# Macaron transformer block: half-step mixture-of-experts, attention, half-step mixture-of-experts

A Trainium2 kernel in Tile, and a series of changes to it. Each change is traced through the code, then its result is given.

The kernel keeps all 2048 token rows in `xs` and adds three residual parts to them: a routed feed-forward with a shared expert at weight one half, a 16-head attention, and the same feed-forward again. `routing` picks four of 64 experts per token, keeps each expert's 32 earliest tokens in `top`, and writes normalized rows, weights and destinations to `xw_d`; `experts` gathers those rows, runs four experts at a time and scatters into `z_d`, which `combine` adds back. Most dense products outside the routed experts split each operand into a high and a low float32r part and issue three matmuls. Python generators are interleaved by `weave` and by the background list `bg`, and only the tensor engine follows a manual order, during attention. Tile supplies all semaphores and gives each tile a slot of its tag at its first write, once an earlier tile's accessors are done.

## The inputs

The reference program's inputs, by name, type and shape:

~~~text
L0_attn_x: float32 [4, 512, 256]
L0_attn_wq_codes: float32 [256, 2048]
L0_attn_wq_scales: float32 [8, 2048]
L0_attn_bq: float32 [2048]
L0_attn_wk_codes: float32 [256, 2048]
L0_attn_wk_scales: float32 [8, 2048]
L0_attn_bk: float32 [2048]
L0_attn_wv_codes: float32 [256, 2048]
L0_attn_wv_scales: float32 [8, 2048]
L0_attn_bv: float32 [2048]
L0_attn_wo_codes: float32 [2048, 256]
L0_attn_wo_scales: float32 [64, 256]
L0_attn_bo: float32 [256]
L0_ffn_router_w: float32 [64, 256]
L0_ffn_router_bias: float32 [64]
L0_ffn_gate_w: float32 [64, 64, 256]
L0_ffn_up_w: float32 [64, 64, 256]
L0_ffn_down_w: float32 [64, 256, 64]
L0_ffn_sh_gate_w: float32 [2, 256, 256]
L0_ffn_sh_up_w: float32 [2, 256, 256]
L0_ffn_sh_down_w: float32 [2, 256, 256]
~~~

## The kernel

This version passes the check below.

~~~python
from contextlib import ExitStack
from itertools import cycle
import concourse.bass as bass
import concourse.tile as tile
from concourse import mybir
from concourse.masks import make_identity
from concourse._compat import with_exitstack
F32 = mybir.dt.float32
FR = mybir.dt.float32r
BF = mybir.dt.bfloat16
U32 = mybir.dt.uint32
AF = mybir.ActivationFunctionType
ALU = mybir.AluOpType
AX = mybir.AxisListType
PSUM = bass.MemoryType.PSUM
DRAM = bass.MemoryType.DRAM
B, S, D = 4, 512, 256
H, HD = 16, 128
N = B * S
NT = N // 128
TB = S // 128
E, K, F, CAP = 64, 4, 64, 32
G = E // 4
NSLOT = E * CAP
XW = D + 2 * E
NEG = -3.0e38
ISQ = 1.0 / (HD ** 0.5)
EPS = 1e-5
XB, HB, WB, PB, TBUF, SH2, WE1, WE2, NSA = 3, 2, 2, 5, 3, 2, 7, 8, 2
@with_exitstack
def macaron_kernel(ctx, tc, x_in, cqk_in, sqk_in, cvo_in, svo_in, bqkv_in, rows_in, rw_in, gu_in, dn_in, sh_in, out):
    nc = tc.nc
    PE, ACT, DVE, POOL = nc.tensor, nc.scalar, nc.vector, nc.gpsimd
    const = ctx.enter_context(tc.tile_pool(name="const", bufs=1))
    common = ctx.enter_context(tc.tile_pool(name="common", bufs=1))
    psum = ctx.enter_context(tc.tile_pool(name="psum", bufs=1, space=PSUM))
    dram = ctx.enter_context(tc.tile_pool(name="dram", bufs=1, space=DRAM))
    NB = dict(pj=3, s=2, pt=2, av=1)
    def bank(tag):
        t = psum.tile([128, 512], F32, name=tag, tag=tag, bufs=NB[tag])
        return t
    def mm3(o, lh, ll, rh, rl, start, stop):
        PE.matmul(o, lhsT=lh, rhs=rh, start=start, stop=False)
        PE.matmul(o, lhsT=lh, rhs=rl, start=False, stop=False)
        PE.matmul(o, lhsT=ll, rhs=rh, start=False, stop=stop)
    xs = const.tile([128, NT, D], F32)
    xv = x_in.rearrange("b (i p) d -> p (b i) d", p=128)
    for t in range(TB):
        (nc.sync if t % 2 == 0 else nc.scalar).dma_start(xs[:, t, :], xv[:, t, :])
    rw = const.tile([128, 2, E], F32)
    nc.scalar.dma_start(rw, rw_in)
    rbias = const.tile([128, E], F32)
    nc.sync.dma_start(rbias, rows_in[0:1, 0:E].partition_broadcast(128))
    bqkv = const.tile([128, 3, H], F32)
    nc.sync.dma_start(bqkv, bqkv_in)
    obias = const.tile([128, D], F32)
    ident = const.tile([128, 128], F32)
    make_identity(nc, ident)
    mhalf = const.tile([128, TB], F32)
    POOL.memset(mhalf, -0.5)
    trif = const.tile([E, E], F32)
    POOL.memset(trif, 1.0)
    POOL.affine_select(out=trif, in_=trif, pattern=[[1, E]], compare_op=ALU.is_gt, fill=0.0, base=0, channel_multiplier=-1)
    rampr = const.tile([E, S], F32)
    POOL.iota(rampr, pattern=[[-1, S]], base=N, channel_multiplier=0, allow_small_or_imprecise_dtypes=True)
    t4 = const.tile([128, NT], F32)
    POOL.iota(t4, pattern=[[K * 128, NT]], base=0, channel_multiplier=K, allow_small_or_imprecise_dtypes=True)
    before = const.tile([E, E], BF)
    POOL.tensor_copy(before, trif)
    identb = const.tile([128, 128], BF)
    POOL.tensor_copy(identb, ident)
    mask4 = const.tile([128, 4], F32)
    POOL.memset(mask4, 1.0)
    POOL.affine_select(out=mask4, in_=mask4, pattern=[[-32, 4]], compare_op=ALU.is_ge, fill=0.0, base=0, channel_multiplier=1)
    POOL.affine_select(out=mask4, in_=mask4, pattern=[[32, 4]], compare_op=ALU.is_ge, fill=0.0, base=31, channel_multiplier=-1)
    shh = const.tile([128, 3072], FR)
    shl = const.tile([128, 3072], FR)
    xw_d = [dram.tile([N + 1, XW], F32, name=f"xw{f}") for f in range(2)]
    z_d = [dram.tile([N * K, D], F32, name=f"z{f}") for f in range(2)]
    wqk_d = dram.tile([H, 128, 1024], F32)
    wvo_d = dram.tile([H // 2, 2, 128, 1024], F32)
    rt = [dict(cnt=None, top=None) for f in range(2)]
    nx = {}
    def layernorm(b, key, ffn, tag="pj", own=None):
        mv = common.tile([128, TB, 2], F32, name="mv", bufs=2)
        rs = common.tile([128, TB], F32, name="rs", bufs=2)
        rstd = common.tile([128, TB], F32, name="rstd", bufs=2)
        for i in range(TB):
            st = common.tile([128, 6], F32, name="st", bufs=2)
            DVE.bn_stats(st, xs[:, b * TB + i, :])
            DVE.bn_aggr(mv[:, i, :], st)
        DVE.tensor_scalar(rs, mv[:, :, 1], EPS, None, ALU.add)
        POOL.tensor_tensor(rstd, rs, mhalf, ALU.pow)
        yield
        xn = common.tile([128, TB, D], F32, name="xn", bufs=2)
        for i in range(TB):
            DVE.tensor_scalar(xn[:, i, :], xs[:, b * TB + i, :], mv[:, i, 0:1], rstd[:, i:i + 1], ALU.subtract, ALU.mult)
        yield
        xh, xl = [own.tile([128, 2, S], FR, name=nm_ + "o") if own is not None else
                  common.tile([128, 2, S], FR, name=nm_, bufs=XB) for nm_ in ("xh", "xl")]
        xf = common.tile([128, 2, S], F32, name="xf", bufs=1) if ffn else None
        for c in range(2):
            p = bank(tag)
            for i in range(TB):
                PE.transpose(p[:, i * 128:(i + 1) * 128], xn[:, i, c * 128:(c + 1) * 128], ident)
            if ffn:
                ACT.copy(xf[:, c, :], p)
            ACT.copy(xh[:, c, :], p)
            if ffn:
                POOL.tensor_tensor(xl[:, c, :], xf[:, c, :], xh[:, c, :].bitcast(F32), ALU.subtract)
            else:
                DVE.tensor_tensor(xl[:, c, :], p, xh[:, c, :].bitcast(F32), ALU.subtract)
            yield
        nx[key] = (xn, xf, xh, xl)
    def routing(f, b, tag="pj"):
        R = rt[f]
        xn, xf, _, _ = nx[f, b]
        nc.sync.dma_start(
            xw_d[f][b * S:(b + 1) * S, 0:D].rearrange("(i p) d -> p i d", p=128), xn)
        lg = bank(tag)
        lg3 = lg[:, 0:TB * E].rearrange("p (i e) -> p i e", e=E)
        for i in range(TB):
            for c in range(2):
                PE.matmul(lg3[:, i, :], lhsT=xf[:, c, i * 128:(i + 1) * 128], rhs=rw[:, c, :],
                          start=c == 0, stop=c == 1)
        lb = common.tile([128, TB, E], F32, name="lb")
        DVE.tensor_tensor(lb, lg3, rbias[:, None, :].to_broadcast([128, TB, E]), ALU.add)
        mx = common.tile([128, TB], F32, name="mx")
        DVE.tensor_reduce(mx, lg3, AX.X, ALU.max)
        ex = common.tile([128, TB, E], F32, name="ex")
        DVE.tensor_tensor(ex, lg3, mx[:, :, None].to_broadcast([128, TB, E]), ALU.subtract)
        yield
        m8 = common.tile([128, TB, 8], F32, name="m8")
        for i in range(TB):
            DVE.max(m8[:, i, :], lb[:, i, :])
        POOL.memset(m8[:, :, K:8], NEG)
        mr = common.tile([128, TB, E], F32, name="mr")
        for i in range(TB):
            DVE.match_replace(mr[:, i, :], m8[:, i, :], lb[:, i, :], -3.3e38)
        sel = common.tile([128, TB, E], BF, name="sel")
        DVE.tensor_tensor(sel, lb, mr, ALU.not_equal)
        yield
        tp = psum.tile([128, 1024], BF, name="selp", tag=tag, bufs=NB[tag])
        for i in range(TB):
            PE.transpose(tp[0:E, i * 128:(i + 1) * 128], sel[:, i, :], identb)
        wk = common.tile([E, CAP + S], F32, name="wk")
        if R["top"] is None:
            POOL.memset(wk[:, 0:CAP], 0.0)
        else:
            DVE.tensor_copy(wk[:, 0:CAP], R["top"])
        DVE.scalar_tensor_tensor(wk[:, CAP:CAP + S], rampr, float(-b * S), tp[0:E, 0:S], ALU.add, ALU.mult)
        selt = common.tile([E, S], BF, name="selt")
        ACT.copy(selt, tp[0:E, 0:S])
        top = common.tile([E, CAP], F32, name="top", bufs=2)
        for r in range(CAP // 8):
            DVE.max(top[:, 8 * r:8 * r + 8], wk)
            if r < CAP // 8 - 1:
                DVE.match_replace(wk, top[:, 8 * r:8 * r + 8], wk, -1.0)
        R["top"] = top
        yield
        wd = common.tile([128, TB, 2, E], F32, name="wd")
        ACT.activation(ex, ex, AF.Exp)
        DVE.tensor_tensor(ex, ex, sel, ALU.mult)
        sm = common.tile([128, TB], F32, name="sm")
        DVE.tensor_reduce(sm, ex, AX.X, ALU.add)
        rsm = common.tile([128, TB], F32, name="rsm")
        DVE.reciprocal(rsm, sm)
        DVE.scalar_tensor_tensor(wd[:, :, 0, :], ex, 0.5, rsm[:, :, None].to_broadcast([128, TB, E]), ALU.mult, ALU.mult)
        kp = bank(tag)
        kp3 = kp[:, 0:TB * E].rearrange("p (i e) -> p i e", e=E)
        for i in range(TB):
            PE.matmul(kp3[:, i, :], lhsT=selt[:, i * 128:(i + 1) * 128], rhs=before, start=True, stop=True)
        DVE.tensor_tensor(wd[:, :, 1, :], kp3, t4[:, b * TB:(b + 1) * TB, None].to_broadcast([128, TB, E]), ALU.add)
        nc.sync.dma_start(
            xw_d[f][b * S:(b + 1) * S, D:XW].rearrange("(i p) e -> p i e", p=128),
            wd.rearrange("p i u e -> p i (u e)"))
        yield
    HS = S // 2
    def shared_ffn(f, b, tags=("pj",), eng=POOL):
        _, _, xh, xl = nx[f, b]
        tg = cycle(tags)
        for half in range(2):
            ts_ = slice(half * HS, half * HS + HS)
            hh = common.tile([128, 4, HS], FR, name="hh", bufs=HB)
            hl = common.tile([128, 4, HS], FR, name="hl", bufs=HB)
            for fc in range(4):
                gp = bank(next(tg))
                for base in (0, 1):
                    o = gp[:, base * HS:base * HS + HS]
                    for c in range(2):
                        sl = slice(base * 1024 + c * 512 + fc * 128, base * 1024 + c * 512 + fc * 128 + 128)
                        mm3(o, shh[:, sl], shl[:, sl], xh[:, c, ts_], xl[:, c, ts_], c == 0, c == 1)
                sg = common.tile([128, HS], F32, name="sg", bufs=2)
                ACT.activation(sg, gp[:, 0:HS], AF.Silu)
                hf = common.tile([128, HS], F32, name="hf", bufs=2)
                DVE.tensor_tensor(hf, sg, gp[:, HS:2 * HS], ALU.mult)
                ACT.copy(hh[:, fc, :], hf)
                eng.tensor_tensor(hl[:, fc, :], hf, hh[:, fc, :].bitcast(F32), ALU.subtract)
                yield
            op = bank(next(tg))
            for i in range(2):
                for fc in range(4):
                    sl = slice(i * 128, (i + 1) * 128)
                    ws = slice(2048 + fc * 256, 2048 + fc * 256 + 256)
                    mm3(op[:, i * D:i * D + D], hh[:, fc, sl], hl[:, fc, sl], shh[:, ws], shl[:, ws], fc == 0, fc == 3)
            t0 = b * TB + half * 2
            xt = xs[:, t0:t0 + 2, :]
            DVE.scalar_tensor_tensor(xt, op.rearrange("p (i d) -> p i d", i=2), 0.5, xt, ALU.mult, ALU.add)
            yield
    ZR = 512
    def clear(f, pool):
        zero = pool.tile([128, D], F32, name="zero")
        POOL.memset(zero, 0.0)
        for q in range(N * K // ZR):
            nc.sync.dma_start(
                z_d[f][q * ZR:(q + 1) * ZR, :].rearrange("(p r) d -> p r d", p=128),
                zero[:, None, :].to_broadcast([128, ZR // 128, D]))
            yield
    def experts(f, pool, wbufs):
        R = rt[f]
        tp = bank("pt")
        PE.transpose(tp[0:CAP, 0:E], R["top"], ident[0:E, 0:E])
        tki = pool.tile([128, G], U32, name="tki")
        tv = tp[0:CAP, 0:E].rearrange("c (g j) -> c j g", j=4)
        tk = pool.tile([128, G], F32, name="tk")
        for j in range(4):
            DVE.tensor_scalar(tk[32 * j:32 * j + 32, :], tv[:, j, :], 0.0, -1.0, ALU.max, ALU.mult)
        DVE.tensor_scalar(tki, tk, float(N), None, ALU.add)
        scat = []
        T = {}
        yield
        def take(g):
            wgu = pool.tile([128, 2, 4, 2 * F], F32, name="wgu", bufs=wbufs)
            nc.sync.dma_start(wgu, gu_in[g])
            if g % 2 == 0:
                wdn = pool.tile([128, 4, D], F32, name="wdn", bufs=(wbufs + 1) // 2)
                nc.sync.dma_start(wdn, dn_in[g // 2])
                T["dn"] = wdn
            wdn = T["dn"]
            xg = pool.tile([128, XW], F32, name="xg", bufs=6)
            POOL.indirect_dma_start(out=xg, out_offset=None, in_=xw_d[f],
                                    in_offset=bass.IndirectOffsetOnAxis(ap=tki[:, g:g + 1], axis=0))
            T[g] = [wgu, wdn, xg]
        def turn(g):
            xg = T[g][2]
            tp = bank("pt")
            for c in range(2):
                PE.transpose(tp[:, c * 128:(c + 1) * 128], xg[:, c * 128:(c + 1) * 128], ident)
            xgt = pool.tile([128, 2, 128], F32, name="xgt", bufs=3)
            ACT.copy(xgt.rearrange("p c s -> p (c s)"), tp[:, 0:256])
            T[g].append(xgt)
        def widen(g):
            wgu, _, xg, xgt = T[g]
            gu = bank("s")
            for c in range(2):
                for j in range(4):
                    PE.matmul(gu[32 * j:32 * j + 32, 0:2 * F], lhsT=xgt[:, c, 32 * j:32 * j + 32],
                              rhs=wgu[:, c, j, :], start=c == 0, stop=c == 1)
            sg = pool.tile([128, F], F32, name="esg", bufs=2)
            ACT.activation(sg, gu[:, 0:F], AF.Silu)
            if g % 2 == 0:
                T["h", g // 2] = pool.tile([128, 2, F], F32, name="eh", bufs=2)
            hi = DVE.tensor_tensor(T["h", g // 2][:, g % 2, :], sg, gu[:, F:2 * F], ALU.mult).ins
            with tc.issue_after(hi):
                wp = pool.tile([128, 2, 4], F32, name="wp", bufs=2)
                xv_ = xg[:, D:XW].rearrange("p (u e) -> p u e", u=2)[:, :, 4 * g:4 * g + 4]
                DVE.tensor_tensor(wp, xv_, mask4[:, None, :].to_broadcast([128, 2, 4]), ALU.mult)
                wsl = pool.tile([128, 2], F32, name="wsl", bufs=5)
                DVE.tensor_reduce(wsl, wp, AX.X, ALU.add)
                dst = pool.tile([128, 1], U32, name="dst", bufs=5)
                DVE.tensor_copy(dst, wsl[:, 1:2])
            T[g] += [wsl, dst]
        def narrow(g):
            _, wdn, _, _, wsl, dst = T.pop(g)
            hb = slice(64 * (g % 2), 64 * (g % 2) + 64)
            if g % 2 == 0:
                hp = bank("av")
                PE.transpose(hp[:, 0:128], T.pop(("h", g // 2)).rearrange("p u f -> p (u f)"), ident)
                ht = pool.tile([128, 128], F32, name="eht", bufs=2)
                ACT.copy(ht, hp[:, 0:128])
                T["ht"] = ht
            ht = T["ht"]
            yp = bank("pt")
            for j in range(4):
                PE.matmul(yp[32 * j:32 * j + 32, 0:D], lhsT=ht[hb, 32 * j:32 * j + 32], rhs=wdn[hb, j, :],
                          start=True, stop=True)
            ys = pool.tile([128, D], F32, name="ys", bufs=4)
            DVE.tensor_scalar(ys, yp[:, 0:D], wsl[:, 0:1], None, ALU.mult)
            ins = POOL.indirect_dma_start(out=z_d[f], out_offset=bass.IndirectOffsetOnAxis(ap=dst, axis=0),
                                          in_=ys, in_offset=None, bounds_check=N * K - 1, oob_is_err=False).ins
            for p in scat:
                tc.declare_no_dep(ins, p, reason="every result has a row of its own")
            scat.append(ins)
        for g in range(G + 6):
            for lag, fn in ((0, take), (3, turn), (4, widen), (6, narrow)):
                if 0 <= g - lag < G:
                    fn(g - lag)
            yield
    def combine(f, b, pool, tag, bufs, store):
        for i in range(TB):
            t = b * TB + i
            gz = pool.tile([128, K, D], F32, name="gz", tag=tag, bufs=bufs)
            nc.sync.dma_start(gz, z_d[f][t * 128 * K:(t + 1) * 128 * K, :].rearrange("(p k) d -> p k d", k=K))
            for k in range(K):
                DVE.tensor_tensor(xs[:, t, :], xs[:, t, :], gz[:, k, :], ALU.add)
            if store:
                nc.sync.dma_start(out[b, i * 128:(i + 1) * 128, :], xs[:, t, :])
            yield
    st_ = {}
    def product(codes, scales, factor=None):
        wc = wpools[0].tile([128, 512], F32, name="wc", bufs=2)
        nc.sync.dma_start(wc, codes)
        ws = wpools[0].tile([128, 512], F32, name="wsc", bufs=2)
        for q in range(4):
            nc.sync.dma_start(ws[32 * q:32 * q + 32, :], scales[q:q + 1, :].partition_broadcast(32))
        if factor is not None:
            POOL.tensor_scalar(ws[:, 0:256], ws[:, 0:256], factor, None, ALU.mult)
        POOL.tensor_tensor(wc, wc, ws, ALU.mult)
        return wc
    def split(w, hi, lo):
        ACT.copy(hi, w)
        POOL.tensor_tensor(lo, w, hi.bitcast(F32), ALU.subtract)
    def head_weights(b, h):
        wqk = wpools[h % 2].tile([128, 2, 2, 256], FR, name="wqk")
        flat = wqk.rearrange("p m u f -> p (m u f)").bitcast(F32)
        if b == 0:
            wc = product(cqk_in[h], sqk_in[h], ISQ)
            split(wc.rearrange("p (m f) -> p m f", m=2), wqk[:, :, 0, :], wqk[:, :, 1, :])
            nc.sync.dma_start(wqk_d[h], flat)
        else:
            nc.sync.dma_start(flat, wqk_d[h])
        st_[b, h, "w"] = wqk
        st_[b, h, "qk"] = [None, None]
    def pair_weights(b, pr):
        t = []
        for m, name in ((0, "wv"), (1, "wo")):
            w = wpools[pr % 2].tile([128, 2, 2, 256], FR, name=name)
            flat = w.rearrange("p u c f -> p (u c f)").bitcast(F32)
            if b == 0:
                wc = product(cvo_in[pr, m], svo_in[pr, m])
                split(wc, w[:, 0].rearrange("p c f -> p (c f)"), w[:, 1].rearrange("p c f -> p (c f)"))
                nc.sync.dma_start(wvo_d[pr, m], flat)
                if m == 1:
                    st_[pr, "wo"] = wc
            else:
                nc.sync.dma_start(flat, wvo_d[pr, m])
            t.append(w)
        st_[b, pr] = t
    def bias_out(pr):
        wc = st_.pop((pr, "wo"))
        bp = bank("pj")
        for h in range(2):
            bvb = common.tile([128, 128], F32, name="bvb", bufs=2)
            DVE.tensor_copy(bvb, bqkv[:, 2, 2 * pr + h:2 * pr + h + 1].to_broadcast([128, 128]))
            PE.matmul(bp[:, 0:D], lhsT=bvb, rhs=wc[:, h * 256:h * 256 + 256], start=h == 0, stop=h == 1)
        DVE.tensor_tensor(obias, obias, bp[:, 0:D], ALU.add)
    def project_v(b, pr, i2):
        _, _, xh, xl = nx["a", b]
        wv = st_[b, pr][0]
        if i2 == 0:
            st_[b, pr] += [at.tile([128, TB, 256], FR, name=nm_, bufs=2) for nm_ in ("vh", "vl")]
        vh, vl = st_[b, pr][2:4]
        p = bank("pj")
        for i in range(2):
            sl = slice((2 * i2 + i) * 128, (2 * i2 + i + 1) * 128)
            for c in range(2):
                mm3(p[:, i * 256:(i + 1) * 256], xh[:, c, sl], xl[:, c, sl],
                    wv[:, 0, c, :], wv[:, 1, c, :], c == 0, c == 1)
        vs = slice(2 * i2, 2 * i2 + 2)
        p3 = p.rearrange("p (i f) -> p i f", i=2)
        ACT.copy(vh[:, vs, :], p3)
        DVE.tensor_tensor(vl[:, vs, :], p3, vh[:, vs, :].bitcast(F32), ALU.subtract)
    def project_qk(b, h, m, at):
        _, _, xh, xl = nx["a", b]
        wqk = st_[b, h, "w"]
        p = bank("pj")
        for c in range(2):
            cs = slice(c * 128, c * 128 + 128)
            mm3(p, wqk[:, m, 0, cs], wqk[:, m, 1, cs], xh[:, c, :], xl[:, c, :], c == 0, c == 1)
        th = at.tile([128, S], FR, name=f"qkh{m}", bufs=2)
        tl = at.tile([128, S], FR, name=f"qkl{m}", bufs=2)
        bias = bqkv[:, m, h:h + 1]
        ACT.activation(th, p, AF.Identity, bias=bias)
        DVE.scalar_tensor_tensor(tl, p, bias, th.bitcast(F32), ALU.add, ALU.subtract)
        st_[b, h, "qk"][m] = (th, tl)
    def scores(u, j, at):
        b, h, hf_ = u
        (qh, ql), (kh, kl) = st_[b, h, "qk"]
        if j == 0:
            st_[u] = dict(p=[], sums=at.tile([128, 2], F32, name="sums", bufs=4),
                          rec=at.tile([128, 2], F32, name="rec", bufs=4))
        i = 2 * hf_ + j
        sl = slice(i * 128, (i + 1) * 128)
        sp = bank("s")
        mm3(sp, qh[:, sl], ql[:, sl], kh, kl, True, True)
        nm = at.tile([128, 1], F32, name="nm", bufs=4)
        DVE.tensor_reduce(nm, sp, AX.X, ALU.max, negate=True)
        p = at.tile([128, S], F32, name="p", bufs=PB)
        ACT.activation(p, sp, AF.Exp, bias=nm, accum_out=st_[u]["sums"][:, j:j + 1])
        st_[u]["p"].append(p)
    def turn_p(u, j, at):
        t = st_[u]
        pt = bank("pt")
        for c in range(2):
            for i in range(2):
                kc = 2 * j + c
                PE.transpose(pt[:, c * 256 + i * 128:c * 256 + (i + 1) * 128],
                             t["p"][i][:, kc * 128:(kc + 1) * 128], ident)
        th = at.tile([128, 2, 256], FR, name="pth", bufs=TBUF)
        tl = at.tile([128, 2, 256], FR, name="ptl", bufs=TBUF)
        pt3 = pt.rearrange("p (c q) -> p c q", c=2)
        ACT.copy(th, pt3)
        DVE.tensor_tensor(tl, pt3, th.bitcast(F32), ALU.subtract)
        t["pt", j] = (th, tl)
        if j == 1:
            DVE.reciprocal(t["rec"], t["sums"])
    def attend(u, j, at):
        b, h, hf_ = u
        t = st_[u]
        hs = slice((h % 2) * 128, (h % 2) * 128 + 128)
        _, _, vh, vl = st_[b, h // 2]
        th, tl = t["pt", j]
        if j == 0:
            t["av"] = bank("av")[:, 0:256]
        for c in range(2):
            kc = 2 * j + c
            mm3(t["av"], vh[:, kc, hs], vl[:, kc, hs], th[:, c, :], tl[:, c, :], kc == 0, kc == TB - 1)
        if j == 1:
            ah = at.tile([128, 256], FR, name="ah", bufs=2)
            al = at.tile([128, 256], FR, name="al", bufs=2)
            ACT.copy(ah, t["av"])
            DVE.tensor_tensor(al, t["av"], ah.bitcast(F32), ALU.subtract)
            t["a"] = (ah, al)
    def project_out(u, j):
        b, h, hf_ = u
        t = st_[u]
        ah, al = t["a"]
        wo = st_[b, h // 2][1]
        sl = slice(j * 128, (j + 1) * 128)
        op = bank("pj")[:, 0:D]
        mm3(op, ah[:, sl], al[:, sl], wo[:, 0, h % 2, :], wo[:, 1, h % 2, :], True, True)
        xt = xs[:, b * TB + 2 * hf_ + j, :]
        DVE.scalar_tensor_tensor(xt, op, t["rec"][:, j:j + 1], xt, ALU.mult, ALU.add)
        if j == 1:
            del st_[u]
    def chain(*gens):
        for g_ in gens:
            yield from g_
    def run(*gens):
        for g_ in gens:
            for _ in g_:
                pass
    def out_bias(b):
        xb = xs[:, b * TB:(b + 1) * TB, :]
        DVE.tensor_tensor(xb, xb, obias[:, None, :].to_broadcast([128, TB, D]), ALU.add)
        yield
    def lazy(fn, *args):
        yield from fn(*args)
    def weave(*gens):
        todo = sorted((((k + 0.5) / n, q) for q, (_, n) in enumerate(gens) for k in range(n)))
        for _, q in todo:
            next(gens[q][0], None)
            yield
        for g_, _ in gens:
            yield from g_
    c0 = ExitStack()
    wpools = [c0.enter_context(tc.tile_pool(name="weights0", bufs=1))]
    c1 = ExitStack()
    p1 = c1.enter_context(tc.tile_pool(name="ffn1", bufs=1))
    zrow = p1.tile([1, XW], F32, name="zrow", tag="xg", bufs=6)
    POOL.memset(zrow[:, 0:D + E], 0.0)
    POOL.memset(zrow[:, D + E:XW], float(N * K))
    shf = []
    for m in range(3):
        t = p1.tile([128, 1024], F32, name="shf", tag="wgu", bufs=WE1)
        nc.sync.dma_start(t, sh_in[:, m * 1024:(m + 1) * 1024])
        shf.append(t)
        if m == 0:
            nc.sync.dma_start(xs[:, TB:2 * TB, :], xv[:, TB:2 * TB, :])
    for b in range(2, B):
        nc.sync.dma_start(xs[:, b * TB:(b + 1) * TB, :], xv[:, b * TB:(b + 1) * TB, :])
    nc.sync.dma_start(obias, rows_in[0:1, E:E + D].partition_broadcast(128))
    for f in range(2):
        nc.sync.dma_start(xw_d[f][N:N + 1, :], zrow)
    def split_shared():
        for m in range(3):
            ms = slice(m * 1024, (m + 1) * 1024)
            ACT.copy(shh[:, ms], shf[m])
            POOL.tensor_tensor(shl[:, ms], shf[m], shh[:, ms].bitcast(F32), ALU.subtract)
            yield
    run(layernorm(0, (0, 0), True, "pt"))
    POOL.tensor_scalar(bqkv[:, 0, :], bqkv[:, 0, :], ISQ, None, ALU.mult)
    lns = chain(*[lazy(layernorm, b, (0, b), True, "pt", p1 if b == 3 else None) for b in range(1, B)])
    run(weave((lns, 4 * (B - 1)), (routing(0, 0, "s"), 4), (split_shared(), 3)))
    main = chain(*[lazy(routing, 0, b, "s") for b in range(1, B)])
    run(weave((main, 4 * (B - 1)), (chain(*[lazy(shared_ffn, 0, b, ("pj", "av", "pj")) for b in range(NSA)]), 10 * NSA),
              (clear(0, p1), 16)))
    run(weave((experts(0, p1, WE1), G + 7), (chain(*[lazy(shared_ffn, 0, b, ("pj",), DVE) for b in range(NSA, B - 1)]), 10 * (B - 1 - NSA))))
    run(combine(0, 0, p1, "wgu", WE1, False))
    head_weights(0, 0)
    pair_weights(0, 0)
    run(layernorm(0, ("a", 0), False, "pt"))
    run(shared_ffn(0, B - 1, ("pj",)))
    c1.close()
    wpools.append(c0.enter_context(tc.tile_pool(name="weights1", bufs=1)))
    c2 = ExitStack()
    at = c2.enter_context(tc.tile_pool(name="attn", bufs=1))
    heads = [(b, h) for b in range(B) for h in range(H)]
    bg = []
    def nsteps(first, last, gen, steps):
        bg.append([first, last, gen, steps, 0])
    for b in range(B):
        nsteps(max(16 * b, 16) - 1, max(16 * b, 16), lazy(out_bias, b), 1)
    nsteps(0, 9, chain(*[lazy(combine, 0, b, common, "gz", 1, False) for b in range(1, B)]), 12)
    nsteps(20, 30, lazy(clear, 1, at), 16)
    for b in range(1, B):
        nsteps(16 * b - 6, 16 * b - 3, lazy(layernorm, b, ("a", b), False), 4)
    for b in range(B - 1):
        e0 = 16 * (b + 1) + 2
        gens = [lazy(layernorm, b, (1, b), True), lazy(routing, 1, b)]
        n = 8
        if b < SH2:
            gens.append(lazy(shared_ffn, 1, b))
            n += 10
        nsteps(e0, e0 + 12, chain(*gens), n)
    def advance(it, frac):
        for e in bg:
            first, last, gen, steps, done = e
            if it < first:
                continue
            want = steps + 1 if it >= last else int((it + frac - first) / (last - first) * steps)
            while e[4] < want:
                e[4] += 1
                try:
                    next(gen)
                except StopIteration:
                    e[4] = 10 ** 9
    L = len(heads)
    units = [(b, h, q) for b, h in heads for q in range(2)]
    def ahead(n, s_):
        if n >= L:
            return
        b, h = heads[n]
        if s_ == 0:
            if n > 0:
                head_weights(b, h)
                if h % 2 == 0:
                    pair_weights(b, h // 2)
        if h % 2 == 0:
            if s_ < 2:
                project_qk(b, h, s_, at)
            else:
                project_v(b, h // 2, s_ - 2)
        elif s_ % 2 == 0:
            project_qk(b, h, s_ // 2, at)
        if b == 0 and h % 2 == 1 and s_ == 1:
            bias_out(h // 2)
    for s_ in range(4):
        ahead(0, s_)
    M = len(units)
    with tc.manual_schedule(engines={mybir.EngineType.PE}):
        for n in range(M + 3):
            for j in range(2):
                if n < M:
                    scores(units[n], j, at)
                if 0 <= n - 1 < M:
                    turn_p(units[n - 1], j, at)
                ahead(n // 2 + 1, 2 * (n % 2) + j)
                q = n - 1 if j == 1 else n - 2
                if 0 <= q < M:
                    attend(units[q], 1 - j, at)
                q = n - 2 if j == 1 else n - 3
                if 0 <= q < M:
                    project_out(units[q], 1 - j)
                advance(n // 2, (2 * (n % 2) + j) / 4)
    for e in bg:
        run(e[2])
    c2.close()
    c0.close()
    with ExitStack() as c3:
        p3 = c3.enter_context(tc.tile_pool(name="ffn2", bufs=1))
        run(layernorm(B - 1, (1, B - 1), True, "pt"), routing(1, B - 1, "s"))
        run(experts(1, p3, WE2))
        for b in range(SH2, B):
            run(shared_ffn(1, b, ("pj",)))
        for b in range(B):
            run(combine(1, b, p3, "wgu", WE2, True))
def kernel(**inputs):
    import numpy as np
    import concourse.bacc as bacc
    from concourse.bass_utils import run_bass_kernel_spmd
    a = {k: np.asarray(v) for k, v in inputs.items()}
    def heads(w):
        return w.reshape(2, -1, 8, 2, 128).transpose(2, 1, 3, 0, 4).reshape(8, -1, 512)
    def pairs(w):
        return w.reshape(2, -1, 8, 256).transpose(2, 1, 0, 3).reshape(8, -1, 512)
    def rows2(w):
        return w.reshape(8, 2, -1, 256).transpose(0, 2, 1, 3).reshape(8, -1, 512)
    def both(x, y):
        return np.stack([x, y], axis=1)
    def by_head(x, y):
        t = both(x, y)
        t = t.reshape(8, 2, -1, 2, 256).transpose(0, 3, 2, 1, 4)
        return t.reshape(16, -1, 512)
    qk = [by_head(*[heads(a[f"L0_attn_w{m}_{k}"]) for m in "qk"]) for k in ("codes", "scales")]
    vo = [both(pairs(a[f"L0_attn_wv_{k}"]), rows2(a[f"L0_attn_wo_{k}"])) for k in ("codes", "scales")]
    bq = np.stack([a[f"L0_attn_b{m}"].reshape(H, HD).T for m in "qkv"], axis=1)
    rows = np.concatenate([a["L0_ffn_router_bias"], a["L0_attn_bo"]])[None, :]
    rw = a["L0_ffn_router_w"].T.reshape(2, 128, E).transpose(1, 0, 2)
    gu = np.stack([a["L0_ffn_gate_w"], a["L0_ffn_up_w"]], axis=1)
    gu = gu.reshape(G, 4, 2, F, 2, 128).transpose(0, 5, 4, 1, 2, 3).reshape(G, 128, 2, 4, 2 * F)
    dn = a["L0_ffn_down_w"].reshape(G // 2, 2, 4, D, F).transpose(0, 1, 4, 2, 3).reshape(G // 2, 128, 4, D)
    def dmaj(w):
        return w.reshape(512, D).T.reshape(2, 128, 512).transpose(1, 0, 2).reshape(128, 1024)
    shd = a["L0_ffn_sh_down_w"].transpose(0, 2, 1).reshape(4, 128, D).transpose(1, 0, 2).reshape(128, 1024)
    sh = np.concatenate([dmaj(a["L0_ffn_sh_gate_w"]), dmaj(a["L0_ffn_sh_up_w"]), shd], axis=1)
    arrays = dict(
        x=a["L0_attn_x"],
        cqk=qk[0], sqk=qk[1], cvo=vo[0], svo=vo[1],
        bqkv=bq, rows=rows, rw=rw, gu=gu, dn=dn, sh=sh,
    )
    nc = bacc.Bacc("TRN2", target_bir_lowering=False, num_devices=1)
    ins, args = {}, []
    for name, v in arrays.items():
        v = np.ascontiguousarray(v)
        ins[f"in_{name}"] = v
        args.append(nc.dram_tensor(f"in_{name}", v.shape, mybir.dt.from_np(v.dtype), kind="ExternalInput").ap())
    args.append(nc.dram_tensor("out_0", (B, S, D), F32, kind="ExternalOutput").ap())
    with tile.TileContext(nc) as tc:
        macaron_kernel(tc, *args)
    r = run_bass_kernel_spmd(nc, [ins], core_ids=[0])
    return r.results[0]["out_0"]
~~~

## The check

Each version is built for the chip and then run in the instruction-level simulator with its race detector on. The run must end, and the outputs must be finite and agree with the reference within bounds. A version can fail by a data race (a PSUM bank conflict among them), a semaphore race, a deadlock, NaN or inf, wrong values, a read of memory that it has not written, or a refusal by the build. The simulator fills memory that was never written with NaN and refuses most reads of bytes that still belong to an earlier tile. Tile gives a tile its slot at its first write; tiles of one tag take their slots in the order in which the code first writes them, while other ready work may be reordered; a deadlock over slots is found when the kernel is built.

## Change 1, to the kernel above

~~~diff
--- before.py
+++ after.py
@@ -58,15 +58,20 @@
     make_identity(nc, ident)
     mhalf = const.tile([128, TB], F32)
     POOL.memset(mhalf, -0.5)
-    trif = const.tile([E, E], F32)
-    POOL.memset(trif, 1.0)
-    POOL.affine_select(out=trif, in_=trif, pattern=[[1, E]], compare_op=ALU.is_gt, fill=0.0, base=0, channel_multiplier=-1)
-    rampr = const.tile([E, S], F32)
-    POOL.iota(rampr, pattern=[[-1, S]], base=N, channel_multiplier=0, allow_small_or_imprecise_dtypes=True)
+    rampr = const.tile([128, S // 2], F32)
+    for h in range(2):
+        POOL.iota(rampr[E * h:E * h + E, :], pattern=[[-1, S // 2]], base=N - h * S // 2, channel_multiplier=0,
+                  allow_small_or_imprecise_dtypes=True)
     t4 = const.tile([128, NT], F32)
     POOL.iota(t4, pattern=[[K * 128, NT]], base=0, channel_multiplier=K, allow_small_or_imprecise_dtypes=True)
-    before = const.tile([E, E], BF)
-    POOL.tensor_copy(before, trif)
+    bef = const.tile([128, 2 * E], F32)
+    POOL.memset(bef, 0.0)
+    for h in range(2):
+        blk = bef[E * h:E * h + E, E * h:E * h + E]
+        POOL.memset(blk, 1.0)
+        POOL.affine_select(out=blk, in_=blk, pattern=[[1, E]], compare_op=ALU.is_gt, fill=0.0, base=0, channel_multiplier=-1)
+    before = const.tile([128, 2 * E], BF)
+    POOL.tensor_copy(before, bef)
     identb = const.tile([128, 128], BF)
     POOL.tensor_copy(identb, ident)
     mask4 = const.tile([128, 4], F32)
@@ -91,10 +96,12 @@
             DVE.bn_aggr(mv[:, i, :], st)
         DVE.tensor_scalar(rs, mv[:, :, 1], EPS, None, ALU.add)
         POOL.tensor_tensor(rstd, rs, mhalf, ALU.pow)
+        nmr = common.tile([128, TB], F32, name="nmr", bufs=2)
+        DVE.scalar_tensor_tensor(nmr, mv[:, :, 0], -1.0, rstd, ALU.mult, ALU.mult)
         yield
         xn = common.tile([128, TB, D], F32, name="xn", bufs=2)
         for i in range(TB):
-            DVE.tensor_scalar(xn[:, i, :], xs[:, b * TB + i, :], mv[:, i, 0:1], rstd[:, i:i + 1], ALU.subtract, ALU.mult)
+            ACT.activation(xn[:, i, :], xs[:, b * TB + i, :], AF.Identity, bias=nmr[:, i:i + 1], scale=rstd[:, i:i + 1])
         yield
         xh, xl = [own.tile([128, 2, S], FR, name=nm_ + "o") if own is not None else
                   common.tile([128, 2, S], FR, name=nm_, bufs=XB) for nm_ in ("xh", "xl")]
@@ -137,21 +144,22 @@
         mr = common.tile([128, TB, E], F32, name="mr")
         for i in range(TB):
             DVE.match_replace(mr[:, i, :], m8[:, i, :], lb[:, i, :], -3.3e38)
-        sel = common.tile([128, TB, E], BF, name="sel")
-        DVE.tensor_tensor(sel, lb, mr, ALU.not_equal)
+        sel = common.tile([128, 2, 2, E], BF, name="sel")
+        halves = "p (h j) e -> p j h e"
+        DVE.tensor_tensor(sel, lb.rearrange(halves, h=2), mr.rearrange(halves, h=2), ALU.not_equal)
         yield
         tp = psum.tile([128, 1024], BF, name="selp", tag=tag, bufs=NB[tag])
-        for i in range(TB):
-            PE.transpose(tp[0:E, i * 128:(i + 1) * 128], sel[:, i, :], identb)
-        wk = common.tile([E, CAP + S], F32, name="wk")
+        for j in range(2):
+            PE.transpose(tp[:, j * 128:(j + 1) * 128], sel[:, j].rearrange("p h e -> p (h e)"), identb)
+        wk = common.tile([128, CAP + S // 2], F32, name="wk")
         if R["top"] is None:
             POOL.memset(wk[:, 0:CAP], 0.0)
         else:
             DVE.tensor_copy(wk[:, 0:CAP], R["top"])
-        DVE.scalar_tensor_tensor(wk[:, CAP:CAP + S], rampr, float(-b * S), tp[0:E, 0:S], ALU.add, ALU.mult)
-        selt = common.tile([E, S], BF, name="selt")
-        ACT.copy(selt, tp[0:E, 0:S])
-        top = common.tile([E, CAP], F32, name="top", bufs=2)
+        DVE.scalar_tensor_tensor(wk[:, CAP:], rampr, float(-b * S), tp[:, 0:S // 2], ALU.add, ALU.mult)
+        selt = common.tile([128, S // 2], BF, name="selt")
+        ACT.copy(selt, tp[:, 0:S // 2])
+        top = common.tile([128, CAP], F32, name="top", bufs=2)
         for r in range(CAP // 8):
             DVE.max(top[:, 8 * r:8 * r + 8], wk)
             if r < CAP // 8 - 1:
@@ -160,17 +168,19 @@
         yield
         wd = common.tile([128, TB, 2, E], F32, name="wd")
         ACT.activation(ex, ex, AF.Exp)
-        DVE.tensor_tensor(ex, ex, sel, ALU.mult)
+        POOL.tensor_tensor(ex.rearrange(halves, h=2), ex.rearrange(halves, h=2), sel, ALU.mult)
         sm = common.tile([128, TB], F32, name="sm")
         DVE.tensor_reduce(sm, ex, AX.X, ALU.add)
         rsm = common.tile([128, TB], F32, name="rsm")
         DVE.reciprocal(rsm, sm)
-        DVE.scalar_tensor_tensor(wd[:, :, 0, :], ex, 0.5, rsm[:, :, None].to_broadcast([128, TB, E]), ALU.mult, ALU.mult)
+        DVE.tensor_scalar(rsm, rsm, 0.5, None, ALU.mult)
+        POOL.tensor_tensor(wd[:, :, 0, :], ex, rsm[:, :, None].to_broadcast([128, TB, E]), ALU.mult)
         kp = bank(tag)
-        kp3 = kp[:, 0:TB * E].rearrange("p (i e) -> p i e", e=E)
-        for i in range(TB):
-            PE.matmul(kp3[:, i, :], lhsT=selt[:, i * 128:(i + 1) * 128], rhs=before, start=True, stop=True)
-        DVE.tensor_tensor(wd[:, :, 1, :], kp3, t4[:, b * TB:(b + 1) * TB, None].to_broadcast([128, TB, E]), ALU.add)
+        for j in range(2):
+            PE.matmul(kp[:, j * 128:(j + 1) * 128], lhsT=selt[:, j * 128:(j + 1) * 128], rhs=before, start=True, stop=True)
+        DVE.tensor_tensor(wd[:, :, 1, :].rearrange(halves, h=2), kp[:, 0:TB * E].rearrange("p (j h e) -> p j h e", j=2, h=2),
+                          t4[:, b * TB:(b + 1) * TB].rearrange("p (h j) -> p j h", h=2)[:, :, :, None].to_broadcast([128, 2, 2, E]),
+                          ALU.add)
         nc.sync.dma_start(
             xw_d[f][b * S:(b + 1) * S, D:XW].rearrange("(i p) e -> p i e", p=128),
             wd.rearrange("p i u e -> p i (u e)"))
@@ -219,7 +229,17 @@
     def experts(f, pool, wbufs):
         R = rt[f]
         tp = bank("pt")
-        PE.transpose(tp[0:CAP, 0:E], R["top"], ident[0:E, 0:E])
+        PE.matmul(tp[0:E, 0:CAP], lhsT=ident[:, E:2 * E], rhs=R["top"], start=True, stop=True)
+        both = pool.tile([E, 2 * CAP], F32, name="both")
+        DVE.tensor_copy(both[:, 0:CAP], R["top"][0:E, :])
+        DVE.tensor_copy(both[:, CAP:], tp[0:E, 0:CAP])
+        first = pool.tile([E, CAP], F32, name="first")
+        for r in range(CAP // 8):
+            DVE.max(first[:, 8 * r:8 * r + 8], both)
+            if r < CAP // 8 - 1:
+                DVE.match_replace(both, first[:, 8 * r:8 * r + 8], both, -1.0)
+        tp = bank("pt")
+        PE.transpose(tp[0:CAP, 0:E], first, ident[0:E, 0:E])
         tki = pool.tile([128, G], U32, name="tki")
         tv = tp[0:CAP, 0:E].rearrange("c (g j) -> c j g", j=4)
         tk = pool.tile([128, G], F32, name="tk")
~~~

The change runs the routing selection on 128 partitions, two token halves by 64 experts, merges both halves' `top` lists in `experts`, and moves the normalization to the scalar engine. Two things are to be checked: whether `sel`, `rampr`, `before` and `kp` keep one token and expert mapping in both halves, and whether `first` holds each expert's 32 earliest tokens, zero-padded.

`sel[:, j, h, :]` is written from token tile i = 2h + j, because `halves` splits i as `(h j)`. The two `PE.transpose` calls put expert e of half h on partition 64h + e, where column c = 128j + p is token 256h + c. `rampr` holds 2048 - 256h - c there, so `wk` receives N minus the token number. Row 64h + e' of `before` is nonzero only in columns 64h + e with e > e', so column 128j + 64h + e of `kp` counts half h alone. The add takes `kp`, `t4` and its output `wd` all as `p j h e`, and the product of `ex` and `sel` uses the same order, so one mapping holds.

Each `top` row is the 32 largest of 32 carried and 256 new values. Unselected entries are 0 and only 24 entries become -1.0, so zeros pad it. `ident[:, E:2*E]` brings partitions 64 to 127 down to 0 to 63. An expert's 32 earliest tokens each lie among the 32 earliest of their own half, and the halves share no token. The four `DVE.max` rounds over the 64 values of `both` therefore leave exactly those, zero-padded.

`nmr` is minus mean times `rstd`, so the Identity activation yields (x - mean) times `rstd`.

Verdict: it passes the check.

Result: the version passed the check.

## Change 2, to the kernel above

~~~diff
--- before.py
+++ after.py
@@ -321,7 +321,7 @@
         ACT.copy(hi, w)
         POOL.tensor_tensor(lo, w, hi.bitcast(F32), ALU.subtract)
     def head_weights(b, h):
-        wqk = wpools[h % 2].tile([128, 2, 2, 256], FR, name="wqk")
+        wqk = common.tile([128, 2, 2, 256], FR, name="wqk", bufs=2)
         flat = wqk.rearrange("p m u f -> p (m u f)").bitcast(F32)
         if b == 0:
             wc = product(cqk_in[h], sqk_in[h], ISQ)
@@ -334,7 +334,7 @@
     def pair_weights(b, pr):
         t = []
         for m, name in ((0, "wv"), (1, "wo")):
-            w = wpools[pr % 2].tile([128, 2, 2, 256], FR, name=name)
+            w = common.tile([128, 2, 2, 256], FR, name=name, bufs=2)
             flat = w.rearrange("p u c f -> p (u c f)").bitcast(F32)
             if b == 0:
                 wc = product(cvo_in[pr, m], svo_in[pr, m])
~~~

The change takes `wqk`, `wv` and `wo` from `common` with two buffers each, in place of one buffer in each of the two weight pools. Two things are to be checked: whether a slot of each tag is rewritten only after the last read of the weights two heads or pairs earlier, and whether `common`, `weights0` and `ffn1` fit in SBUF together.

With `bufs=2`, head n + 2 reuses the `wqk` slot of head n, whose last `project_qk` stands before `ahead(n + 2, 0)`. Pair pr + 2 asks for the `wo` slot of pair pr at pass n = 4pr + 6, and the last `project_out` of pair pr stands in that same pass. Tile holds the write until that matmul, whose `ah` and `al` were made a pass earlier, so the reuse is ordered.

Each of `wqk`, `wv` and `wo` is 1024 words, 4 KB per partition. Six slots add 24 KB to `common`, which then holds about 94.3 KB; `const` holds about 45.2 KB. `weights0` keeps `wc` and `wsc`, 8 KB. The Trainium skill's SBUF page gives about 208 KiB usable, which leaves roughly 60.5 KB.

`ffn1` needs `wgu` 28 KB, `wdn` 16, `xg` 9, `xho` and `xlo` 8, `ys` 4, `xgt` 3, and about 4 for the rest: 72 KB. `common` and `weights0` are both open when `p1` is entered. `weights1`, where the second set would have come after `c1.close()`, saves nothing here. `ffn1` cannot be placed, and the build stops there.

Verdict: the build refuses it.

Result: the version was refused by the build.

~~~text
ValueError: Not enough space for pool "ffn1" with 72 kb per partition, max_allocated=0 in MemoryType.SB. There was 60.3125 kb per partition left
  Pool allocated at kernel.py:469
  line 630, in kernel: macaron_kernel(tc, *args)
~~~

## Change 3, on top of change 1

~~~diff
--- before.py
+++ after.py
@@ -26,7 +26,7 @@
 NEG = -3.0e38
 ISQ = 1.0 / (HD ** 0.5)
 EPS = 1e-5
-XB, HB, WB, PB, TBUF, SH2, WE1, WE2, NSA = 3, 2, 2, 5, 3, 2, 7, 8, 2
+XB, HB, WB, PB, TBUF, SH2, SH3, WE1, WE2, NSA = 3, 2, 2, 5, 3, 1, 3, 7, 8, 2
 @with_exitstack
 def macaron_kernel(ctx, tc, x_in, cqk_in, sqk_in, cvo_in, svo_in, bqkv_in, rows_in, rw_in, gu_in, dn_in, sh_in, out):
     nc = tc.nc
@@ -324,7 +324,7 @@
             for k in range(K):
                 DVE.tensor_tensor(xs[:, t, :], xs[:, t, :], gz[:, k, :], ALU.add)
             if store:
-                nc.sync.dma_start(out[b, i * 128:(i + 1) * 128, :], xs[:, t, :])
+                nc.scalar.dma_start(out[b, i * 128:(i + 1) * 128, :], xs[:, t, :])
             yield
     st_ = {}
     def product(codes, scales, factor=None):
@@ -600,10 +600,11 @@
     with ExitStack() as c3:
         p3 = c3.enter_context(tc.tile_pool(name="ffn2", bufs=1))
         run(layernorm(B - 1, (1, B - 1), True, "pt"), routing(1, B - 1, "s"))
-        run(experts(1, p3, WE2))
-        for b in range(SH2, B):
+        run(weave((experts(1, p3, WE2), G + 7), (chain(*[lazy(shared_ffn, 1, b, ("pj",)) for b in range(SH2, SH3)]), 10 * (SH3 - SH2))))
+        for b in range(SH3):
+            run(combine(1, b, p3, "wgu", WE2, True))
+        for b in range(SH3, B):
             run(shared_ffn(1, b, ("pj",)))
-        for b in range(B):
             run(combine(1, b, p3, "wgu", WE2, True))
 def kernel(**inputs):
     import numpy as np
~~~

The change weaves `shared_ffn` for batches 1 and 2 into the second `experts`, leaves batch 3 until after the first three `combine` calls, and stores `out` from the scalar queue. Two things are to be checked: whether the three `XB` slots of `xh` and `xl` hold every batch still unread, and whether each `xs` row has all its additions before its store.

Batch 0's `shared_ffn` remains a background step (`b < SH2`), ending by head step 30. Batch 1's second-feed-forward `xh` and `xl` are made in a `bg` entry that starts at head step 34, and stay live into the weave. The entry that makes attention's pair for batch 3 starts at 42, while batch 2's pair is last read by `ahead(47, 2)` at 46: three live pairs. The entry for batch 2's own pair starts at 50, and the pair takes the slot freed at 46. After the loop, `ahead(63, 2)` has read attention's last pair, so `layernorm(B - 1, (1, B - 1), True, "pt")` takes that slot. Batches 1, 2 and 3 then fill exactly three slots, and none waits on a reader that comes after it.

`bg` has finished batch 0's `shared_ffn` by head step 30, before `for e in bg: run(e[2])`. `weave` ends in `yield from g_` for every generator, so batches 1 and 2, and all of `experts`, are traced before the first `combine`. Batch 3 runs `shared_ffn` before `combine` in the same trip. Inside `combine` the four `DVE.tensor_tensor` adds precede the store of the same `xs` row. Tile's dependency tracking makes the scalar-queue DMA wait for those writes, so each row is complete when stored.

Verdict: it passes the check.

Result: the version passed the check.

## Change 4, on top of change 1

~~~diff
--- before.py
+++ after.py
@@ -64,13 +64,12 @@
                   allow_small_or_imprecise_dtypes=True)
     t4 = const.tile([128, NT], F32)
     POOL.iota(t4, pattern=[[K * 128, NT]], base=0, channel_multiplier=K, allow_small_or_imprecise_dtypes=True)
-    bef = const.tile([128, 2 * E], F32)
-    POOL.memset(bef, 0.0)
+    bef = const.tile([128, E], F32)
+    POOL.memset(bef, 1.0)
     for h in range(2):
-        blk = bef[E * h:E * h + E, E * h:E * h + E]
-        POOL.memset(blk, 1.0)
-        POOL.affine_select(out=blk, in_=blk, pattern=[[1, E]], compare_op=ALU.is_gt, fill=0.0, base=0, channel_multiplier=-1)
-    before = const.tile([128, 2 * E], BF)
+        POOL.affine_select(out=bef[E * h:E * h + E, :], in_=bef[E * h:E * h + E, :], pattern=[[1, E]],
+                           compare_op=ALU.is_gt, fill=0.0, base=0, channel_multiplier=-1)
+    before = const.tile([128, E], BF)
     POOL.tensor_copy(before, bef)
     identb = const.tile([128, 128], BF)
     POOL.tensor_copy(identb, ident)
~~~

The change narrows `bef` and `before` from a block-diagonal 128 by 128 matrix to two triangular 64-column blocks stacked on the partitions. Two things are to be checked: whether the width of `before` matches the `kp` slice that each matmul in `routing` writes, and whether the contraction over all 128 partitions of `selt` keeps the counts of the two token halves apart.

`PE.matmul(kp[:, j * 128:(j + 1) * 128], ..., rhs=before, ...)` in `routing` is untouched by the diff, and its output slice is 128 columns for j = 0 and for j = 1. The Trainium skill's page on the tensor engine states that a matmul computes `lhsT.T @ rhs`, so the output has as many columns as `rhs`. `before` is now `const.tile([128, E], BF)`, 64 columns. The product is 128 by 64 and the destination is 128 by 128. The first such matmul traced is j = 0 in the fourth step of `routing(0, 0, "s")`, inside the first `weave`. The build refuses it there.

The contraction holds a second fault. `selt` carries half 0 on partitions 0 to 63 and half 1 on 64 to 127, for tokens p of tiles j and 2 + j. Both triangular blocks now feed the same column e, so each sum would add the selected lower experts of two different tokens, and `wd[:, :, 1, :]` would receive wrong destination rows. That fault lies in values and would appear only when the kernel runs, whereas the shapes are compared while it is being built, so the width is met first.

Verdict: the build refuses it.

Result: the version was refused by the build.

~~~text
AssertionError: matmul output free dimension mismatch: expected 64 (rhs free dimension), but got 128
  line 513, in macaron_kernel: run(weave((lns, 4 * (B - 1)), (routing(0, 0, "s"), 4), (split_shared(), 3)))
  line 470, in run: for _ in g_:
  line 481, in weave: next(gens[q][0], None)
  line 179, in routing: PE.matmul(kp[:, j * 128:(j + 1) * 128], lhsT=selt[:, j * 128:(j + 1) * 128], rhs=before, start=True, stop=True)
~~~

## Change 5, to the kernel above

~~~diff
--- before.py
+++ after.py
@@ -92,12 +92,12 @@
         DVE.tensor_scalar(rs, mv[:, :, 1], EPS, None, ALU.add)
         POOL.tensor_tensor(rstd, rs, mhalf, ALU.pow)
         yield
-        xn = common.tile([128, TB, D], F32, name="xn", bufs=2)
+        xn = common.tile([128, TB, D], F32, name="xn", bufs=1)
         for i in range(TB):
             DVE.tensor_scalar(xn[:, i, :], xs[:, b * TB + i, :], mv[:, i, 0:1], rstd[:, i:i + 1], ALU.subtract, ALU.mult)
         yield
-        xh, xl = [own.tile([128, 2, S], FR, name=nm_ + "o") if own is not None else
-                  common.tile([128, 2, S], FR, name=nm_, bufs=XB) for nm_ in ("xh", "xl")]
+        xh = common.tile([128, 2, S], FR, name="xh", bufs=XB)
+        xl = common.tile([128, 2, S], FR, name="xl", bufs=XB)
         xf = common.tile([128, 2, S], F32, name="xf", bufs=1) if ffn else None
         for c in range(2):
             p = bank(tag)
~~~

The change gives `xn` one buffer in place of two and takes every `xh` and `xl`, batch 3's in the first feed-forward included, from `common`'s `XB` slots. Two things are to be checked: whether `routing` and the transposes can release `xn` without waiting on a later `layernorm`, and whether `shared_ffn(0, 0)` can free an `xh` and `xl` slot before the fourth `layernorm` finishes.

Batch b's `xn` in the first feed-forward has two kinds of reader: eight `PE.transpose` calls in its own `layernorm`, and the first DMA of `routing(0, b)`. That DMA needs only `xn`; the transposes need "pt" banks, while `routing` uses "s". `routing(0, 1)` stands in the code after the `xn` writes of batches 2 and 3, but those writes merely wait for the slot while Tile schedules the ready DMA. During attention each `routing(1, b)` issues its DMA before the next `layernorm` begins: near head step 21 against 26, and 37 against 42. No reader of an `xn` waits on a later `layernorm`, so one slot suffices.

Batches 0, 1 and 2 fill the three `XB` slots, and batch 3's first write to `xh` waits for the last gate and up matmul of `shared_ffn(0, 0)`, the last one there to read `xh`. That generator reads batch 0's `xh` and `xl`, `shh` and `shl` from `split_shared`, takes "pj" and "av" banks, and updates batch 0's rows of `xs`. The waiting `layernorm` holds "pt" banks and its own `xn` and `xf`, none of which `shared_ffn(0, 0)` uses. It therefore finishes and frees a slot for batch 3; `shared_ffn(0, 1)` then frees one for `("a", 0)`.

Verdict: it passes the check.

Result: the version passed the check.
